# A change to a kernel

A Trainium2 kernel in raw Bass. Each change is traced through the code before it is run; then its result is given, and at the end why.

## The inputs

From the reference program:

~~~python
kernel_name = 'mk_flamingo_gated_d2_seqx_r4_350b77'
~~~

The reference program's inputs, by name, type and shape:

~~~text
x: float32 [8, 112, 256]
ctx_1024: float32 [8, 375, 256]
g_xattn: float32 [2]
g_ffn: float32 [2]
L0_xattn_gamma_x: float32 [256]
L0_xattn_beta_x: float32 [256]
L0_xattn_gamma_l: float32 [256]
L0_xattn_beta_l: float32 [256]
L0_xattn_Wq: float32 [256, 512]
L0_xattn_Wkv: float32 [256, 1024]
L0_xattn_Wo: float32 [512, 256]
L0_ffn_gate_w: float32 [256, 8]
L0_ffn_bias: float32 [8]
L0_ffn_up_w: float32 [8, 256, 1024]
L0_ffn_up_b: float32 [8, 1024]
L0_ffn_down_w: float32 [8, 1024, 256]
L0_ffn_down_b: float32 [8, 256]
L0_ffn_sw_up: float32 [256, 1024]
L0_ffn_sb_up: float32 [1024]
L0_ffn_sw_down: float32 [1024, 256]
L0_ffn_sb_down: float32 [256]
L1_xattn_Wq: float32 [256, 256]
L1_xattn_bq: float32 [256]
L1_xattn_Wk: float32 [256, 256]
L1_xattn_bk: float32 [256]
L1_xattn_Wv: float32 [256, 256]
L1_xattn_bv: float32 [256]
L1_xattn_Wo: float32 [256, 256]
L1_xattn_bo: float32 [256]
L1_ffn_sim_matrix: float32 [256, 16]
L1_ffn_gates: float32 [16]
L1_ffn_q_proj: float32 [16, 256, 64]
L1_ffn_k_proj: float32 [16, 256, 64]
L1_ffn_v_proj: float32 [16, 256, 64]
L1_ffn_o_proj: float32 [16, 64, 256]
~~~

## The kernel

This version passes the check below. Parts that the changes do not touch are left out, as marked.

~~~python
from contextlib import ExitStack
import numpy as np
import concourse.bass as bass
from concourse import mybir
F32 = mybir.dt.float32
F32R = mybir.dt.float32r
ALU = mybir.AluOpType
ACT = mybir.ActivationFunctionType
AX = mybir.AxisListType.X
P = 128
B, TQ, D = 8, 112, 256
TK = 375
TOK = B * TQ
KC = D // P
CR = TK // 3
H0, DH0 = 8, 64
NK0 = TK + TQ
KP0 = 122
NKP0 = 4 * KP0
E0, FF = 8, 1024
FM = FF // P
SLOT = P
NTILE = (2 * TOK - E0) // SLOT + E0
# ... lines 24 to 27 left out
def positive(v):
    return not isinstance(v, int) or v > 0
def hold(eng, waits_seen):
    eng.sem_inc(waits_seen, 1)
def build(nc, a, out, xs, ys):
    ctx = ExitStack()
    with ctx:
        def sb(name, shape, dt=F32):
            return ctx.enter_context(nc.sbuf_tensor(name, shape, dt))
        def sem(name):
            return ctx.enter_context(nc.semaphore(name))
        ps = ctx.enter_context(nc.psum_tensor("ps", [P, 8, 512], F32))
# ... lines 40 to 46 stand in the diff
        ones = sb("ones", [P, P])
        mhalf = sb("mhalf", [P, 32])
        phalf = sb("phalf", [P, 32])
        x = sb("x", [TQ, B, D])
        xn = sb("xn", [TQ, B, D])
        xnT = sb("xnT", [P, KC, TOK])
        OT = sb("OT", [P, 4, TOK])
        gate = sb("gate", [P, 4])
        tgate = sb("tgate", [P, 4])
# ... lines 56 to 62 left out
        rinv = sb("rinv", [P, 4])
        wbuf0 = sb("wbuf0", [P, 2 * FM * D])
        acc = sb("acc", [TQ, B, D])
# ... lines 66 to 74 left out
        before = sb("before", [TQ, TQ])
# ... lines 76 to 95 left out
        gates = sb("gates", [P, E1])
        sgate = sb("sgate", [P, E1])
# ... lines 98 to 112 left out
        def layout(start, *shapes):
            views, at = [], start
            for shape in shapes:
                n = int(np.prod(shape[1:]))
                names = " ".join("abcd"[:len(shape) - 1])
                v = arena[0:shape[0], at:at + n].rearrange(
                    f"p ({names}) -> p {names}", **dict(zip("abcd", shape[1:])))
                views.append(v)
# ... lines 121 to 132 stand in the diff
        qm_0 = OT[:, 2:4, :].rearrange("p c q -> p (c q)").rearrange("p (h q) -> p h q", h=H1)
        vm, qm = (vm_0, vm_1), (qm_0, qm_1)
        NEAR = 5
        near = wbuf0[:, 0:NEAR * KC * TK].rearrange("p (b c k) -> p b c k", b=NEAR, c=KC)
        (far,) = layout(19024, [P, B - NEAR, KC, TK])
        (wqkv,) = layout(ARENA - 6144, [P, KC, E1, 3 * DH2])
# ... lines 139 to 157 left out
        s_const, s_x, s_w0, s_small, s_w1, s_wF = (sem(n) for n in (
            "consts_loaded", "x_loaded", "w_l0_loaded", "small_loaded", "w_l1_loaded", "w_l1ffn_loaded"))
        s_cx = [sem("ctx_loaded_even"), sem("ctx_loaded_odd")]
        s_fill = sem("constants_made")
        s_seen = sem("waits_seen")
        s_tanh = sem("gates_tanh")
        s_stat, s_rstd, s_xn = sem("stats_done"), sem("rstd_done"), sem("xn_done")
        s_xt, s_xte = sem("xn_transposed"), sem("xnT_ready")
        s_op = sem("outproj_done")
# ... lines 167 to 177 stand in the diff
        s_rTe = sem("l1_inversesT_ready")
        s_res1, s_stat1, s_rstd1, s_sq1, s_glog, s_glogd = (sem("l1_rows_" + n) for n in (
            "added", "stats", "rstd", "squared", "gating_products", "gating_taken"))
# ... lines 181 to 187 left out
        s_zero, s_mask, s_rank, s_idx, s_own = (sem(n) for n in (
# ... lines 189 to 203 left out
        s_sge, s_sgz = sem("gates_exp"), sem("gates_loaded")
# ... lines 205 to 212 left out
        def _(sp):
            def ctx_load(n, dst, p):
                sp.dma_start(dst[p], a["ctx"][n, :, :].rearrange("(p t) d -> p t d", t=3)).then_inc(s_cx[p], 16)
            sp.dma_start(x[:, :, :], a["x"].rearrange("b q d -> q b d")).then_inc(s_x, 16)
# ... lines 217 to 224 stand in the diff
            ctx_load(1, cx, 1)
            sp.dma_start(wo, a["wo"].rearrange("(c p) n -> p c n", p=P)).then_inc(s_w0, 16)
            small = [
                (gate[:, :], a["gate"].rearrange("(a n) -> a n", a=1).broadcast_to([P, 4])),
# ... lines 229 to 239 left out
                (gates[:, :], a["gates"].rearrange("(a n) -> a n", a=1).broadcast_to([P, E1])),
            ]
            for dst, src in small:
                sp.dma_start(dst, src).then_inc(s_small, 16)
            assert len(small) == N_SMALL
            sp.dma_start(sw_u, a["sw_up"].rearrange("(c p) n -> p c n", p=P)).then_inc(s_shw, 16)
# ... lines 246 to 259 stand in the diff
                             a["down_w"][e, :, :].rearrange("(m p) n -> p m n", p=P)).then_inc(s_wd, 16)
            def e_up_load(i):
# ... lines 262 to 266 left out
            def e_rows_load(i):
                if i >= 3:
                    sp.wait_ge(s_xgt, i - 2)
                sp.dma_start(xg[:, i % 3, :], xs[i * SLOT:(i + 1) * SLOT, :]).then_inc(s_xg[i % 3], 16)
# ... lines 271 to 301 left out
        def _(pool):
            pool.memset(ones[:, :], 1.0).then_inc(s_fill, 1)
            pool.memset(mhalf[:, :], -0.5).then_inc(s_fill, 1)
            pool.memset(phalf[:, :], 0.5).then_inc(s_fill, 1)
            pool.memset(kvin_0[:, :, NK0:NKP0], 0.0).then_inc(s_fill, 1)
            pool.memset(kvin_1[:, :, NK0:NKP0], 0.0).then_inc(s_fill, 1)
            pool.memset(probs[:, :, NK0:NKP0], 0.0).then_inc(s_fill, 1)
            pool.memset(wtok[:, :, E0:E0 + 1], 1.0).then_inc(s_fill, 1)
            pool.memset(acc[:, :, :], 0.0).then_inc(s_fill, 1)
            pool.wait_ge(s_fill, N_FILL)
            chain = [0]
            def link(ins):
                chain[0] += 1
                ins.then_inc(s_link_p, 1)
                pool.wait_ge(s_link_p, chain[0])
# ... lines 317 to 320 left out
            def ctx_norm(n, p, late=False):
                pool.wait_ge(s_cstat, n + 1)
                hold(pool, s_seen)
                pool.tensor_scalar(vepsc[:, :], mvc[:, :, 1], EPS, None, ALU.add).then_inc(s_crstd, 1)
                pool.wait_ge(s_crstd, 2 * n + 1)
                pool.tensor_tensor(rstdc[:, :], vepsc[:, :], mhalf[0:CR, 0:3], ALU.pow).then_inc(s_crstd, 1)
                pool.wait_ge(s_crstd, 2 * n + 2)
                if positive(n - 1):
                    pool.wait_ge(L0["t1"], (n - 1) * KC)
# ... lines 330 to 333 left out
                ins.then_inc(s_hat, 1)
            def latents(n, p):
                if positive(n - 1):
                    pool.wait_ge(L0["v"], (n - 1) * 4)
                pool.tensor_copy(kvin[p][:, :, TK:NK0], xnT[:, :, bass.ds(n * TQ, TQ)]).then_inc(s_lat, 1)
# ... lines 339 to 357 left out
            pool.wait_ge(s_zero, 16 * 3)
# ... lines 359 to 386 left out
            pool.memset(vm_0[:, :, :, :], 0.0).then_inc(s_fill, 1)
            pair_rstd(2)
            pool.memset(vm_1[:, :, :, :], 0.0).then_inc(s_fill, 1)
            pair_rstd(3)
            def spread(n):
                pool.wait_ge(s_kve, 4 * n + 4)
                if n == 0:
                    pool.wait_ge(s_fill, N_FILL + 2)
                if n >= 2:
                    pool.wait_ge(L1["pv"], (n - 1) * 4)
                src = vc[:, n].rearrange("p j (g o d) -> p j g o d", o=2, d=DH1)
# ... lines 398 to 411 left out
            def q_heads(n):
                if n >= 2:
                    pool.wait_ge(L1["s"], (n - 1) * H1)
                for c in range(KC):
                    pool.wait_ge(s_qt, n * KC + c + 1)
                    pool.tensor_tensor(qm[n % 2][:, 8 * c:8 * c + 8, :],
                                       qt[:, c, :].unsqueeze(1).broadcast_to([P, 8, TQ]),
                                       headmask[:, :].unsqueeze(2).broadcast_to([P, 8, TQ]), ALU.mult).then_inc(L1["qe"], 1)
# ... lines 420 to 443 left out
        def _(act):
            def xnT_out(k, scale, bias):
                for t in range(B):
                    act.wait_ge(s_xt, k * B + t + 1)
                    for c in range(KC):
                        src = ps[:, t, c * TQ:(c + 1) * TQ]
# ... lines 450 to 456 left out
            act.wait_ge(s_const, 16 * N_CONST)
            def l0_t1(n, p):
                for c in range(KC):
                    act.wait_ge(L0["t1"], n * KC + c + 1)
                    if c == 0 and positive(n - 1):
                        act.wait_ge(L0["v"], (n - 1) * 4)
# ... lines 463 to 475 stand in the diff
                    act.wait_ge(L0["pv"], (n - 1) * H0 // 2)
                act.activation(v0[p][:, j, :], ps[0:KP0, l0_bank("v", n, j), :], ACT.Copy).then_inc(L0["ve"], 1)
            def l0_exp(n, h):
                g = n * H0 + h
                act.wait_ge(L0["max"], g + 1)
                if positive(g - 3):
                    act.wait_ge(L0["pt"], g - 3)
                act.activation(probs[:, h % 4, 0:NK0], ps[0:TQ, h % 2, 0:NK0], ACT.Exp, bias=negmax[0:TQ, h % 2:h % 2 + 1],
                               accum_out=rsum[0:TQ, h % 4:h % 4 + 1]).then_inc(L0["exp"], 1)
            def l0_pt(g):
                act.wait_ge(L0["pt"], g + 1)
                if g > 3:
                    act.wait_ge(L0["pv"], (g - 4) // 2 + 1)
                act.activation(pT[:, g % 4, :], ps[0:KP0, 2 + g % 2, 0:4 * TQ], ACT.Copy).then_inc(L0["pte"], 1)
            def l0_ot(n):
                act.wait_ge(L0["pv"], (n + 1) * H0 // 2)
                if n >= 2:
                    act.wait_ge(s_op, n - 1)
                act.activation(ot0[:, n % 2], ps[:, 4, 0:4 * TQ].rearrange("p (c q) -> p c q", c=4),
                               ACT.Copy).then_inc(L0["ote"], 1)
            def l0_x(n):
                act.wait_ge(s_xt, B + n + 1)
                act.activation(xnT[:, :, n * TQ:(n + 1) * TQ],
                               ps[:, l0_bank("x", n, 0), 0:KC * TQ].rearrange("p (c q) -> p c q", c=KC), ACT.Copy)\
                   .then_inc(s_xte, 1)
            def l0_r(n):
# ... lines 502 to 536 stand in the diff
                half, m = u // FM, u % FM
                act.wait_ge(s_up, u + 1)
                if u >= 4:
                    act.wait_ge(s_down, u - 3)
                act.activation(hs[:, u % 4, :], ps[:, u % 2, 0:4 * TQ], ACT.Gelu, bias=upb[:, m:m + 1]).then_inc(s_gelu, 1)
            l0_x(6)
# ... lines 543 to 551 left out
            act.activation(wT[:, 0:4 * TQ], ps[0:E0 + 1, 7, 0:4 * TQ], ACT.Copy).then_inc(s_wte, 1)
            for u in range(FM, 2 * FM):
                sh_gelu(u)
                if u == FM + 2:
                    act.wait_ge(s_wt, 2)
                    act.activation(wT[:, 4 * TQ:], ps[0:E0 + 1, 7, 0:4 * TQ], ACT.Copy).then_inc(s_wte, 1)
# ... lines 558 to 567 left out
            def kv_out(n):
                for k in range(KC):
                    act.wait_ge(s_kv, 4 * n + k + 1)
                    act.activation(kT[:, n, k, :], ps[:, k, 0:TK], ACT.Identity, bias=b1[:, 1, k:k + 1]).then_inc(s_kve, 1)
                act.wait_ge(s_kv, 4 * n + 3)
                act.activation(vc[:, n, 0:2, :].rearrange("p j d -> p (j d)"), ps[0:CR, 2, :], ACT.Copy).then_inc(s_kve, 1)
                act.wait_ge(s_kv, 4 * n + 4)
                act.activation(vc[:, n, 2, :], ps[0:CR, 3, 0:D], ACT.Copy).then_inc(s_kve, 1)
            def rowsT_out(t):
                act.wait_ge(s_xt, 2 * B + t + 1)
                act.activation(xnT[:, :, t * TQ:(t + 1) * TQ], ps[:, 4 + t % 2 * (t < B - 1), 0:KC * TQ].rearrange("p (c q) -> p c q", c=KC),
                               ACT.Copy).then_inc(s_xte, 1)
# ... lines 580 to 584 left out
            def l1_exp(n, h):
                g = n * H1 + h
                act.wait_ge(L1["max"], g + 1)
                if positive(g - 3):
                    act.wait_ge(L1["pt"], g - 3)
                if h == 0 and n >= 2:
                    act.wait_ge(s_rall, n - 1)
                act.activation(probs1[:, h % 4, :], ps[0:TQ, S_BANKS[h % 4], 0:TK], ACT.Exp, bias=negmax[0:TQ, h % 4:h % 4 + 1],
                               accum_out=rsum1[:, n % 2, HEADS[h]:HEADS[h] + 1]).then_inc(L1["exp"], 1)
            def l1_pt(g):
                act.wait_ge(L1["pt"], g + 1)
                if g >= 8:
                    act.wait_ge(L1["pv"], g // 4 - 1)
                act.activation(pT1[:, g % 8, :], ps[0:CR, 2, 0:3 * TQ], ACT.Copy).then_inc(s_pta, 1)
            def l1_x(n):
                act.wait_ge(s_xt, 3 * B + n + 1)
                act.activation(xnT[:, :, n * TQ:(n + 1) * TQ], ps[:, 5, 0:KC * TQ].rearrange("p (c q) -> p c q", c=KC),
                               ACT.Copy).then_inc(s_xte, 1)
# ... lines 603 to 605 left out
            def gate_exp(k):
                lo, hi = (0, GA * E1) if k == 0 else (GA * E1, B * E1)
                act.wait_ge(s_gz, k + 1)
                act.activation(g1[:, 2, lo:hi], g1[:, 1, lo:hi], ACT.Exp).then_inc(s_gexp, 1)
# ... lines 610 to 623 left out
            def f_att(n, step):
# ... lines 625 to 628 left out
                if step == 2:
                    act.wait_ge(s_nm, n + 1)
                    act.activation(pr2, scm, ACT.Exp, bias=am[:, 0:1], accum_out=am[:, 1:2]).then_inc(s_ex, 1)
                if step == 4:
                    act.wait_ge(s_p2, n + 1)
                    act.activation(pT2, ps[0:TQ, 6, 0:TQ], ACT.Copy).then_inc(s_p2e, 1)
# ... lines 635 to 645 left out
        def _(dve):
            chain = [0]
            def link(ins):
                chain[0] += 1
                ins.then_inc(s_link_v, 1)
                dve.wait_ge(s_link_v, chain[0])
            def ctx_stats(n, p):
                dve.wait_ge(s_cx[p], (n // 2 + 1) * 16 if isinstance(n, int) else n * 8 + (8 if p else 16))
                if positive(n):
                    dve.wait_ge(s_hat, n)
                for t in range(3):
                    ins = dve.bn_stats(st6c[:, t, :], cx[p][:, t, :])
                    ins.then_inc(s_cst, 1)
                dve.wait_ge(s_cst, n * 3 + 3)
                hold(dve, s_seen)
                for t in range(3):
                    ins = dve.bn_aggr(mvc[:, t, :], st6c[:, t, :])
                ins.then_inc(s_cstat, 1)
# ... lines 664 to 680 left out
            def residual(k, g, bias):
                dve.wait_ge(s_tanh, 1)
                for t in range(B):
                    dve.wait_ge(s_op, k * B + t + 1)
                    src = ps[0:TQ, t, 0:D]
                    if bias is not None:
                        link(dve.tensor_tensor(xn[:, t, :], src, bias[0:TQ, :], ALU.add))
                        src = xn[:, t, :]
                    ins = dve.scalar_tensor_tensor(x[:, t, :], src, tgate[0:TQ, g:g + 1], x[:, t, :], ALU.mult, ALU.add)
                link(ins)
            dve.wait_ge(s_fill, N_FILL)
            ctx_stats(0, 0)
            dve.wait_ge(s_x, 16)
            tile_stats(x)
            tile_norm(0, x, last=False)
            tile_stats(xn)
# ... lines 697 to 713 stand in the diff
                   .then_inc(L["max"], 1)
            def l1_max(n, h):
                dve.wait_ge(L1["s"], n * H1 + h + 1)
                dve.tensor_reduce(negmax[0:TQ, h % 4:h % 4 + 1], ps[0:TQ, S_BANKS[h % 4], 0:TK], AX, ALU.max, negate=True)\
                   .then_inc(L1["max"], 1)
            def softmax_norm(L, g, h, buf, n):
                dve.wait_ge(L["exp"], g + 1)
                r = h % 4
                dve.reciprocal(rinv[0:TQ, r:r + 1], rsum[0:TQ, r:r + 1]).then_inc(L["rinv"], 1)
                dve.wait_ge(L["rinv"], g + 1)
                dve.tensor_scalar(buf[:, r, 0:n], buf[:, r, 0:n], rinv[0:TQ, r:r + 1], None, ALU.mult)\
                   .then_inc(L["norm"], 1)
            def l0_rows(n):
                if n == 0:
                    dve.wait_ge(s_tanh, 1)
                dve.wait_ge(s_op, n + 1)
                dve.scalar_tensor_tensor(x[:, n, :], ps[0:TQ, l0_bank("o", n, 0), 0:D], tgate[0:TQ, 0:1], x[:, n, :],
                                         ALU.mult, ALU.add).then_inc(s_res, 1)
                dve.wait_ge(s_res, n + 1)
                link(dve.bn_stats(st6[:, n, :], x[:, n, :]))
                dve.bn_aggr(mv[:, n, :], st6[:, n, :]).then_inc(s_bstat, 1)
            def l0_norm(n):
                dve.wait_ge(s_brstd, n + 1)
                dve.tensor_scalar(xn[:, n, :], x[:, n, :], mv[:, n, 0:1], rstd[:, n:n + 1], ALU.subtract, ALU.mult)\
                   .then_inc(s_xn, 1)
            def l0_logits(n):
                if n == 0:
                    dve.wait_ge(s_small, 16 * N_SMALL)
# ... lines 742 to 767 stand in the diff
            l0_norm(7)
            l0_logits(7)
# ... lines 770 to 789 left out
            dve.tensor_tensor(rt[:, 9, :], rt[:, 4, :], rt[:, 7, :], ALU.add).then_inc(s_mask, 1)
# ... lines 791 to 819 left out
            dve.wait_ge(s_zero, 16 * 3)
            def sh_take(half):
                dve.wait_ge(s_down, (half + 1) * FM)
# ... lines 823 to 838 left out
            def e_take(i):
# ... lines 840 to 842 left out
                dve.tensor_copy(yo[:, i % 2, :], ps[:, 4 + i % 2, 0:D]).then_inc(s_ye, 1)
# ... lines 844 to 884 left out
            def l1_q(n, p):
                dve.wait_ge(L1["q"], (n + 1) * KC)
# ... lines 887 to 891 left out
                if n == 0:
                    dve.wait_ge(s_qt, KC)
                    for c in range(KC):
                        for r in (0, 1):
                            rows = slice(64 * r, 64 * r + 64)
# ... lines 897 to 970 left out
            def l1_ot(n):
# ... lines 972 to 975 left out
                dve.tensor_tensor(OT[:, 0:KC, n * TQ:(n + 1) * TQ], ps[:, 4, 0:KC * TQ].rearrange("p (c q) -> p c q", c=KC),
                                  rinvT[:, :].rearrange("p (c q) -> p c q", c=KC), ALU.mult).then_inc(L1["ote"], 1)
# ... lines 978 to 1008 left out
            def f_mix(n, p, g):
# ... lines 1010 to 1012 left out
                for o, m in ((0, mix0), (1, mix1)):
                    src = ps[0:TQ, g % 4, o * 192:o * 192 + 192]
# ... lines 1015 to 1022 left out
                if g == 7:
                    dve.wait_ge(s_mx, n * 8 + 8)
                    dve.tensor_tensor(qkv[:, p, :], mix0, mix1, ALU.add).then_inc(s_qkv, 1)
# ... lines 1026 to 1072 left out
        def _(pe):
# ... lines 1074 to 1081 left out
            pe.wait_ge(s_const, 16 * N_CONST)
            def l0_t1(n, p):
                pe.wait_ge(s_hat, n + 1)
                for c in range(KC):
                    bank = l0_bank_free("t1", n, c)
                    for t in range(3):
                        ins = T(ps[:, bank, t * CR:(t + 1) * CR], hat[p][:, t, c * P:(c + 1) * P], CR)
                    ins.then_inc(L0["t1"], 1)
            def l0_bank_free(kind, n, j):
                i = L0_SEQ.index((kind, n, j))
                if i >= 3:
                    was, m, k = L0_SEQ[i - 3]
                    if was == "o":
                        pe.wait_ge(s_res, m + 1)
                    elif was == "x":
# ... lines 1097 to 1114 stand in the diff
                    bank = l0_bank_free(kind, n, j)
                    for c in range(KC):
                        if kind == "k":
                            ins = pe.matmul(ps[:, bank, 0:NK0], wkv[:, c, j * P:(j + 1) * P], kvin[p][:, c, 0:NK0],
                                            start=(c == 0), stop=(c == KC - 1))
                        else:
                            ins = pe.matmul(ps[0:KP0, bank, :], kvin[p][:, c, j * KP0:(j + 1) * KP0],
                                            wkv[:, c, 512:1024], start=(c == 0), stop=(c == KC - 1))
                    ins.then_inc(L0[kind], 1)
            def l0_o(n):
                pe.wait_ge(L0["ote"], n + 1)
                bank = l0_bank_free("o", n, 0)
                for c in range(4):
                    ins = pe.matmul(ps[0:TQ, bank, 0:D], ot0[:, n % 2, c, :], wo[:, c, :], start=(c == 0), stop=(c == 3))
                ins.then_inc(s_op, 1)
            def l0_x(n):
                pe.wait_ge(s_xn, B + n + 1)
                bank = l0_bank_free("x", n, 0)
                for c in range(KC):
                    ins = T(ps[:, bank, c * TQ:(c + 1) * TQ], xn[:, n, c * P:(c + 1) * P], TQ)
                ins.then_inc(s_xt, 1)
            def l0_r(n):
                if n == 0:
                    pe.wait_ge(s_small, 16 * N_SMALL)
                pe.wait_ge(s_xte, B + n + 1)
                bank = l0_bank_free("r", n, 0)
                for c in range(KC):
# ... lines 1142 to 1156 stand in the diff
                    pe.wait_ge(L0["pte"], g - 1)
                for j in range(4):
                    ins = T(ps[0:KP0, 2 + h % 2, j * TQ:(j + 1) * TQ], probs[:, h % 4, j * KP0:(j + 1) * KP0], TQ)
                ins.then_inc(L0["pt"], 1)
            def l0_pv(n, h):
                p, g = n % 2, n * H0 + h
                pe.wait_ge(L0["pte"], g + 2)
                if h == 0:
                    pe.wait_ge(L0["ve"], (n + 1) * 4)
                    if n:
                        pe.wait_ge(L0["ote"], n)
                for j in range(4):
                    for k in (0, 1):
                        ins = pe.matmul(ps[64 * k:64 * k + 64, 4, (h // 2) * TQ:(h // 2 + 1) * TQ],
                                        v0[p][:, j, (h + k) * DH0:(h + k + 1) * DH0],
# ... lines 1172 to 1210 stand in the diff
                    pe.wait_ge(s_gelu, u - 1)
                for c in range(KC):
                    ins = pe.matmul(ps[:, u % 2, 0:4 * TQ], sw_u[:, c, m * P:(m + 1) * P],
                                    xnT[:, c, half * 4 * TQ:(half + 1) * 4 * TQ], start=(c == 0), stop=(c == KC - 1))
                ins.then_inc(s_up, 1)
            def sh_down(u):
                half, m = u // FM, u % FM
                pe.wait_ge(s_gelu, u + 1)
                if m == FM - 1:
                    pe.wait_ge(s_wte, half + 1)
# ... lines 1221 to 1249 left out
            pe.wait_ge(L0["exp"], B * H0)
# ... lines 1251 to 1255 left out
            pe.wait_ge(L0["pte"], B * H0)
# ... lines 1257 to 1315 left out
            def kv(n):
                src = near[:, n] if n < NEAR else far[:, n - NEAR]
# ... lines 1318 to 1365 left out
            def l1_s(n, p, u):
# ... lines 1367 to 1371 left out
                for r in (0, 1):
                    h = HEADS[2 * u + r]
                    pe.matmul(ps[0:TQ, S_BANKS[(2 * u + r) % 4], 0:TK], qm[p][64 * r:64 * r + 64, h, :],
                              kT[64 * r:64 * r + 64, n, h // 8, :], start=True, stop=True,
                              tile_position=(64 * r, 0)).then_inc(L1["s"], 1)
# ... lines 1377 to 1468 left out
            pe.wait_ge(L1["exp"], B * H1)
# ... lines 1470 to 1519 left out
            for n in range(1, B):
                for g in range(8):
                    f_qkv(n, n % 2, g)
                    if n == 1 and g == 0:
                        l1_g(7)
                        pe.wait_ge(s_glogd, B)
                        pe.wait_ge(L1["ote"], B)
                    f_att(n - 1, (n - 1) % 2, g)
            for g in range(8):
                f_att(7, 1, g)
                if g in (1, 2, 4, 5):
# ... lines 1531 to 1561 stand in the diff
    c = {"ident": np.eye(P, dtype=np.float32)}
    inv = (1.0 / np.float32(10000.0) ** (np.arange(0, DH0, 2, dtype=np.float32) / np.float32(DH0))).astype(np.float32)
# ... lines 1564 to 1573 stand in the diff
    c["lower"] = np.tile((SLOT * np.tril(np.ones((E0, E0), np.float32), -1)).reshape(1, -1), (TQ, 1))
    c["edges"] = np.tile(SLOT * np.arange(7, dtype=np.float32), (TQ, 1))
    c["firsts"] = SLOT * np.arange(NTILE, dtype=np.float32)[None, :]
    c["causal"] = np.where(np.arange(TQ)[None, :] <= np.arange(TQ)[:, None], 0.0, -3e38).astype(np.float32)
    return c
def kernel(**inputs):
    import concourse.bacc as bacc
    from concourse.bass_utils import run_bass_kernel_spmd
# ... lines 1582 to 1591 stand in the diff
        "down_w": i["L0_ffn_down_w"], "down_b": i["L0_ffn_down_b"], "sw_up": i["L0_ffn_sw_up"],
        "upb": np.concatenate([i["L0_ffn_sb_up"], i["L0_ffn_up_b"].reshape(-1)]).reshape((E0 + 1) * FM, P).T,
        "sw_down": i["L0_ffn_sw_down"], "sb_down": i["L0_ffn_sb_down"],
        "w1q": i["L1_xattn_Wq"].T, "w1k": i["L1_xattn_Wk"].T, "w1v": i["L1_xattn_Wv"].T, "w1o": i["L1_xattn_Wo"].T,
        "bqk": np.concatenate([chunks(i["L1_xattn_" + n]) for n in ("bq", "bk")], 1), "bv": i["L1_xattn_bv"],
        "ctxT": i["ctx_1024"].transpose(0, 2, 1), "bo": i["L1_xattn_bo"], "sim": i["L1_ffn_sim_matrix"], "gates": i["L1_ffn_gates"],
# ... lines 1598 to 1606 left out
    xs = nc.dram_tensor("slot_rows", (NTILE * SLOT, D), F32).ap()
# ... lines 1608 to 1611 left out
~~~

## The check

Each version is built for the chip and then run in the instruction-level simulator with its race detector on. The run must end, and the outputs must be finite and agree with the reference within bounds. A version can fail by a data race, a semaphore race, a deadlock, NaN or inf, wrong values, a read of memory that it has not written, or a refusal by the build. The simulator fills memory that was never written with NaN and refuses most reads of bytes that still belong to an earlier tile. The race detector takes semaphore waits and drains, with what follows from them, as order. Queue order serves between TensorE's matmuls and transposes, except in the row-tile case below; on another engine it does not order a compute instruction's write after an earlier compute instruction's read, whatever the distance. It also counts as data races, when nothing orders them, two engines on one PSUM bank and 32-partition quadrant, reads included; two matmuls from different row tiles of one tiling mode into one bank and quadrant; and two Pool instructions in which different Q7 cores both read or both write the same 16 partitions, the cores being counted from each operand's start partition. A wait on an engine's compute instruction covers its earlier compute instructions. Most reads of SBUF or PSUM bytes last written under another tensor's name are refused, padding included.

## Change 1, to the kernel above

~~~diff
--- before.py
+++ after.py
@@ -40,7 +40,6 @@
         ident = sb("ident", [P, P])
         cos_t = sb("cos_t", [P, NK0])
         sin_t = sb("sin_t", [P, NK0])
-        qsign = sb("qsign", [P, 1])
         headmask = sb("headmask", [P, 8])
         iota = sb("iota", [P, 16])
         causal = sb("causal", [TQ, TQ])
@@ -121,12 +120,14 @@
                 at += n
             assert at <= ARENA, at
             return views
-        (wq, wkv, wo, cx_0, cx_1, hat_0, hat_1, kvin_0, kvin_1, kaug_0, kaug_1, v_0, v_1, qa_0, qa_1, probs, pT,
-         ) = layout(0, [P, KC, H0, P], [P, KC, 1024], [P, 4, D], [CR, 3, D], [CR, 3, D],
-                    [CR, 3, D], [CR, 3, D], [P, KC, NKP0], [P, KC, NKP0], [P, H0, NKP0], [P, H0, NKP0],
-                    [KP0, 4, 512], [KP0, 4, 512], [P, H0, TQ], [P, H0, TQ], [TQ, 4, NKP0], [KP0, 4, 4 * TQ])
-        cx, hat, kvin, kaug = (cx_0, cx_1), (hat_0, hat_1), (kvin_0, kvin_1), (kaug_0, kaug_1)
-        v0, qaug = (v_0, v_1), (qa_0, qa_1)
+        (wq, wkv, wo, cx_0, cx_1, hat_0, hat_1, kvin_0, kvin_1, kr, kraw_0, kraw_1, ksw_0, ksw_1, v_0, v_1, qa_0, qa_1,
+         probs, pT,
+         ) = layout(0, [P, KC, H0 * DH0], [P, KC, 1024], [P, 4, D], [CR, 3, D], [CR, 3, D],
+                    [CR, 3, D], [CR, 3, D], [P, KC, NKP0], [P, KC, NKP0], [P, 4, NKP0], [P, NKP0], [P, NKP0],
+                    [P, NKP0], [P, NKP0], [KP0, 4, 512], [KP0, 4, 512], [P, 4, TQ], [P, 4, TQ], [TQ, 4, NKP0],
+                    [KP0, 4, 4 * TQ])
+        cx, hat, kvin = (cx_0, cx_1), (hat_0, hat_1), (kvin_0, kvin_1)
+        kraw, ksw, v0, qh = (kraw_0, kraw_1), (ksw_0, ksw_1), (v_0, v_1), (qa_0, qa_1)
         (kT, vc, vm_0, vm_1, qt, qm_1, probs1, pT1,
          ) = layout(0, [P, B, KC, TK], [CR, B, 3, D], [CR, 3, H1, 32], [CR, 3, H1, 32], [P, KC, TQ],
                     [P, H1, TQ], [TQ, 4, TK], [CR, 8, 3 * TQ])
@@ -167,11 +168,11 @@
         s_cst, s_cstat, s_crstd, s_hat, s_lat = (sem(n) for n in (
             "ctx_partial_stats", "ctx_stats", "ctx_rstd", "ctx_normed", "latents_in"))
         s_link_v, s_link_p, s_link_a = sem("vector_chain"), sem("pool_chain"), sem("scalar_chain")
-        def ring(tag):
-            return {n: sem(f"{tag}_{n}") for n in (
-                "t1", "q", "k", "v", "t1e", "qe", "ke", "ve", "s", "max", "exp", "rinv",
-                "norm", "pt", "pte", "pv", "ote")}
-        L0, L1 = ring("l0"), ring("l1")
+        def ring(tag, names):
+            return {n: sem(f"{tag}_{n}") for n in names.split()}
+        L0 = ring("l0", "t1 q k v t1e qe ke ve s max exp rinv norm pt pte pv ote")
+        s_kraw, s_ksw = sem("l0_k_copied"), sem("l0_k_halves_swapped")
+        L1 = ring("l1", "q qe s max exp pt pv ote")
         s_qt = sem("l1_q_biased")
         s_pta, s_ptv = sem("l1_pT_even_ready"), sem("l1_pT_odd_ready")
         s_rall, s_rw1, s_rT = sem("l1_sums_inverted"), sem("l1_inverses_spread"), sem("l1_inverses_transposed")
@@ -217,8 +218,7 @@
             ctx_load(0, cx, 0)
             sp.dma_start(ident[:, :], a["ident"]).then_inc(s_const, 16)
             sp.dma_start(affine[:, :, :].rearrange("p a c -> p (a c)"), a["affine"]).then_inc(s_const, 16)
-            sp.dma_start(qsign[:, :], a["qsign"]).then_inc(s_const, 16)
-            sp.dma_start(wq, a["wq"].rearrange("(c p) h m -> p c h m", p=P)).then_inc(s_w0, 16)
+            sp.dma_start(wq, a["wq"].rearrange("(c p) n -> p c n", p=P)).then_inc(s_w0, 16)
             sp.dma_start(cos_t[:, :], a["cos"]).then_inc(s_const, 16)
             sp.dma_start(sin_t[:, :], a["sin"]).then_inc(s_const, 16)
             sp.dma_start(wkv, a["wkv"].rearrange("(c p) n -> p c n", p=P)).then_inc(s_w0, 16)
@@ -246,14 +246,23 @@
             sp.dma_start(sw_d, a["sw_down"].rearrange("(m p) n -> p m n", p=P)).then_inc(s_shw, 16)
             for k, name in enumerate(("w1q", "w1k", "w1v", "w1o")):
                 sp.dma_start(w1[:, k], a[name].rearrange("(c p) n -> p c n", p=P)).then_inc(s_w1, 16)
-            with sp.Fori(0, 3) as i:
-                for p in (0, 1):
-                    sp.wait_ge(s_hat, i * 2 + p + 1)
-                    ctx_load(i * 2 + p + 2, cx, p)
-            sp.wait_ge(s_fill, N_FILL)
-            for k in range(3):
-                sp.dma_start(xs[k * B * TQ:(k + 1) * B * TQ, :].rearrange("(t p) d -> p t d", p=TQ), acc[:, :, :])\
-                  .then_inc(s_zero, 16)
+            def clear_slots():
+                sp.wait_ge(s_fill, N_FILL)
+                for k in range(3):
+                    sp.dma_start(xs[k * B * TQ:(k + 1) * B * TQ, :].rearrange("(t p) d -> p t d", p=TQ), acc[:, :, :])\
+                      .then_inc(s_zero, 16)
+            for n in range(B):
+                for m in range(4):
+                    i = 4 * n + m
+                    if m == 1 and n + 2 < B:
+                        sp.wait_ge(s_hat, n + 1)
+                        ctx_load(n + 2, cx, n % 2)
+                    sp.wait_ge(s_kraw, i + 1)
+                    for at in (0, 32, 64, 96):
+                        sp.dma_start(ksw[i % 2][at:at + 32, 0:NK0], kraw[i % 2][at ^ 32:(at ^ 32) + 32, 0:NK0])\
+                          .then_inc(s_ksw, 16)
+                if n == 2:
+                    clear_slots()
             sp.wait_ge(s_op, B)
             for e in range(E0):
                 sp.dma_start(wd[:, e, :].rearrange("p (m n) -> p m n", m=FM),
@@ -463,13 +472,17 @@
                     act.activation(kvin[p][:, c, 0:TK], ps[:, l0_bank("t1", n, c), 0:TK], ACT.Identity,
                                    scale=affine[:, 0, c:c + 1], bias=affine[:, 1, c:c + 1]).then_inc(L0["t1e"], 1)
             def l0_q(n, p):
-                for k in range(2):
-                    act.wait_ge(L0["q"], n * 2 + k + 1)
-                    if k == 0 and positive(n - 1):
-                        act.wait_ge(L0["s"], (n - 1) * H0)
-                    bank = l0_bank("q", n, k)
-                    act.activation(qaug[p][:, 4 * k:4 * k + 4, :].rearrange("p h q -> p (h q)"),
-                                   ps[:, bank, 0:4 * TQ], ACT.Copy, scale=qsign[:, 0:1]).then_inc(L0["qe"], 1)
+                act.wait_ge(L0["q"], n + 1)
+                if positive(n - 1):
+                    act.wait_ge(L0["s"], (n - 1) * H0)
+                act.activation(qh[p].rearrange("p h q -> p (h q)"), ps[:, l0_bank("q", n, 0), 0:4 * TQ], ACT.Copy, scale=0.125)\
+                   .then_inc(L0["qe"], 1)
+            def l0_k(n, m):
+                i = 4 * n + m
+                act.wait_ge(L0["k"], i + 1)
+                if i >= 2:
+                    act.wait_ge(L0["ke"], i - 1)
+                act.activation(kraw[i % 2][:, 0:NK0], ps[:, l0_bank("k", n, m), 0:NK0], ACT.Copy).then_inc(s_kraw, 1)
             def l0_v(n, p, j):
                 act.wait_ge(L0["v"], n * 4 + j + 1)
                 if j == 0 and positive(n - 1):
@@ -502,35 +515,42 @@
                 act.wait_ge(s_rz, n + 1)
                 act.activation(rt[:, 1, n * E0:(n + 1) * E0], rt[:, 0, n * E0:(n + 1) * E0], ACT.Exp, scale=-1.0)\
                    .then_inc(s_rexp, 1)
-            def l0_batch(n, p, nxt):
-                for h in range(H0):
-                    l0_exp(n, h)
-                    if n >= 2 and h == 1:
-                        l0_x(n - 2)
-                    if n >= 2 and h == 5:
-                        l0_r(n - 2)
-                    if n == 0 and h == 6:
-                        act.wait_ge(s_small, 16 * N_SMALL)
-                        act.activation(tgate[:, :], gate[:, :], ACT.Tanh).then_inc(s_tanh, 1)
-                        act.activation(sgate[:, :], gates[:, :], ACT.Exp, scale=-1.0).then_inc(s_sge, 1)
-                    if nxt:
-                        if h == 2:
-                            l0_t1(n + 1, 1 - p)
-                        if h == 3:
-                            l0_q(n + 1, 1 - p)
-                        if h >= 4:
-                            l0_v(n + 1, 1 - p, h - 4)
-                    if h >= 2 or n:
-                        l0_pt(n * H0 + h - 2)
-                    if h == 4 and n:
-                        l0_ot(n - 1)
+            def l0_step(n, u):
+                g, p, q = n * H0 + 2 * u, n % 2, (n + 1) % 2
+                l0_exp(n, 2 * u)
+                if g:
+                    l0_pt(g - 2)
+                if n and u == 1:
+                    l0_ot(n - 1)
+                l0_exp(n, 2 * u + 1)
+                if g:
+                    l0_pt(g - 1)
+                if n == 0 and u == 3:
+                    act.wait_ge(s_small, 16 * N_SMALL)
+                    act.activation(tgate[:, :], gate[:, :], ACT.Tanh).then_inc(s_tanh, 1)
+                    act.activation(sgate[:, :], gates[:, :], ACT.Exp, scale=-1.0).then_inc(s_sge, 1)
+                if u < 2:
+                    l0_k(n, u + 2)
+                    l0_v(n, p, u + 2)
+                elif n + 1 < B:
+                    if u == 2:
+                        l0_t1(n + 1, q)
+                        l0_q(n + 1, q)
+                    l0_k(n + 1, u - 2)
+                    l0_v(n + 1, q, u - 2)
+                if n >= 2 and u == 1:
+                    l0_x(n - 2)
+                if n >= 2 and u == 3:
+                    l0_r(n - 2)
             l0_t1(0, 0)
             xnT_out(0, 2, 3)
             l0_q(0, 0)
-            for j in range(4):
+            for j in (0, 1):
+                l0_k(0, j)
                 l0_v(0, 0, j)
             for n in range(B):
-                l0_batch(n, n % 2, n + 1 < B)
+                for u in range(H0 // 2):
+                    l0_step(n, u)
             l0_pt(8 * H0 - 2)
             l0_pt(8 * H0 - 1)
             def sh_gelu(u):
@@ -697,17 +717,16 @@
             tile_norm(1, xn)
             ctx_stats(1, 1)
             dve.wait_ge(s_const, 16 * N_CONST)
-            def l0_k(n, p, m):
-                dve.wait_ge(L0["k"], n * 4 + m + 1)
-                if m == 0 and positive(n - 1):
-                    dve.wait_ge(L0["s"], (n - 1) * H0)
-                bank = l0_bank("k", n, m)
-                for half in (0, 1):
-                    src = ps[64 * half:64 * half + 64, bank, 0:NK0]
-                    h = 2 * m + half
-                    dve.tensor_tensor(kaug[p][0:64, h, 0:NK0], src, cos_t[64 * half:64 * half + 64, :], ALU.mult)
-                    ins = dve.tensor_tensor(kaug[p][64:128, h, 0:NK0], src, sin_t[64 * half:64 * half + 64, :], ALU.mult)
-                ins.then_inc(L0["ke"], 1)
+            def l0_rope(n, m):
+                i = 4 * n + m
+                dve.wait_ge(s_kraw, i + 1)
+                if n:
+                    dve.wait_ge(L0["s"], (n - 1) * H0 + 2 * m + 2)
+                k, w = kr[:, m, 0:NK0], ksw[i % 2][:, 0:NK0]
+                link(dve.tensor_tensor(k, kraw[i % 2][:, 0:NK0], cos_t[:, :], ALU.mult))
+                dve.wait_ge(s_ksw, 64 * (i + 1))
+                link(dve.tensor_tensor(w, w, sin_t[:, :], ALU.mult))
+                dve.tensor_tensor(k, k, w, ALU.add).then_inc(L0["ke"], 1)
             def softmax_max(L, g, h, n):
                 dve.wait_ge(L["s"], g + 1)
                 dve.tensor_reduce(negmax[0:TQ, h % 2:h % 2 + 1], ps[0:TQ, h % 2, 0:n], AX, ALU.max, negate=True)\
@@ -742,26 +761,28 @@
                 dve.wait_ge(s_rlog, n + 1)
                 dve.tensor_tensor(rt[:, 0, n * E0:(n + 1) * E0], ps[0:TQ, l0_bank("r", n, 0), 0:E0], gbias[0:TQ, :],
                                   ALU.add).then_inc(s_rz, 1)
-            def l0_batch(n, p, nxt, stats):
-                for h in range(H0):
-                    softmax_max(L0, n * H0 + h, h, NK0)
-                    if n >= 2 and h == 4:
-                        l0_logits(n - 2)
-                    if nxt and h >= 4:
-                        l0_k(n + 1, 1 - p, h - 4)
-                    if h >= 1 or positive(n):
-                        softmax_norm(L0, n * H0 + h - 1, (h - 1) % 8, probs, NKP0)
-                    if stats and h == 2:
-                        ctx_stats(n + 2, p)
-                    if n >= 2 and h == 0:
-                        l0_norm(n - 2)
-                    if n and h == 6:
-                        l0_rows(n - 1)
-            for m in range(4):
-                l0_k(0, 0, m)
+            def l0_step(n, u):
+                g = n * H0 + 2 * u
+                softmax_max(L0, g, 2 * u, NK0)
+                softmax_max(L0, g + 1, 2 * u + 1, NK0)
+                if u < 3:
+                    l0_rope(n, u + 1)
+                elif n + 1 < B:
+                    l0_rope(n + 1, 0)
+                softmax_norm(L0, g, 2 * u, probs, NKP0)
+                if n and u == 3:
+                    l0_rows(n - 1)
+                softmax_norm(L0, g + 1, 2 * u + 1, probs, NKP0)
+                if n >= 2 and u == 0:
+                    l0_norm(n - 2)
+                if n + 2 < B and u == 1:
+                    ctx_stats(n + 2, n % 2)
+                if n >= 2 and u == 2:
+                    l0_logits(n - 2)
+            l0_rope(0, 0)
             for n in range(B):
-                l0_batch(n, n % 2, n + 1 < B, n + 2 < B)
-            softmax_norm(L0, 8 * H0 - 1, 7, probs, NKP0)
+                for u in range(H0 // 2):
+                    l0_step(n, u)
             l0_norm(6)
             l0_logits(6)
             l0_rows(7)
@@ -1097,18 +1118,19 @@
                         pe.wait_ge(s_xte, B + m + 1)
                     elif was == "r":
                         pe.wait_ge(s_rz, m + 1)
+                    elif was == "k":
+                        pe.wait_ge(s_kraw, 4 * m + k + 1)
                     else:
                         pe.wait_ge(L0[was + "e"], m * L0_PER[was] + k + 1)
                 return 5 + i % 3
             def l0_q(n, p):
                 pe.wait_ge(s_lat, n + 1)
-                for k in range(2):
-                    bank = l0_bank_free("q", n, k)
-                    for h in range(4):
-                        for c in range(KC):
-                            ins = pe.matmul(ps[:, bank, h * TQ:(h + 1) * TQ], wq[:, c, 4 * k + h, :],
-                                            kvin[p][:, c, TK:NK0], start=(c == 0), stop=(c == KC - 1))
-                    ins.then_inc(L0["q"], 1)
+                bank = l0_bank_free("q", n, 0)
+                for m in range(4):
+                    for c in range(KC):
+                        ins = pe.matmul(ps[:, bank, m * TQ:(m + 1) * TQ], wq[:, c, m * P:(m + 1) * P],
+                                        kvin[p][:, c, TK:NK0], start=(c == 0), stop=(c == KC - 1))
+                ins.then_inc(L0["q"], 1)
             def l0_kv(n, p, j):
                 pe.wait_ge(L0["t1e"], (n + 1) * KC)
                 for kind in ("k", "v"):
@@ -1142,15 +1164,17 @@
                     ins = pe.matmul(ps[0:TQ, bank, 0:E0], xnT[:, c, n * TQ:(n + 1) * TQ], gw[:, c, :],
                                     start=(c == 0), stop=(c == KC - 1))
                 ins.then_inc(s_rlog, 1)
-            def l0_s(n, p, h):
-                g = n * H0 + h
-                if h == 0:
-                    pe.wait_ge(L0["qe"], (n + 1) * 2)
-                    pe.wait_ge(L0["ke"], (n + 1) * 4)
-                if positive(g - 1):
-                    pe.wait_ge(L0["exp"], g - 1)
-                pe.matmul(ps[0:TQ, h % 2, 0:NK0], qaug[p][:, h, :], kaug[p][:, h, 0:NK0], start=True, stop=True)\
-                  .then_inc(L0["s"], 1)
+            def l0_s(n, p, u):
+                g = n * H0 + 2 * u
+                if u == 0:
+                    pe.wait_ge(L0["qe"], n + 1)
+                pe.wait_ge(L0["ke"], 4 * n + u + 1)
+                if g:
+                    pe.wait_ge(L0["exp"], g)
+                for r in (0, 1):
+                    rows = slice(64 * r, 64 * r + 64)
+                    pe.matmul(ps[0:TQ, r, 0:NK0], qh[p][rows, u, :], kr[rows, u, 0:NK0], start=True, stop=True,
+                              tile_position=(64 * r, 0)).then_inc(L0["s"], 1)
             def l0_pt(g, h):
                 pe.wait_ge(L0["norm"], g + 1)
                 if positive(g - 1):
@@ -1172,39 +1196,41 @@
                                         pT[:, (g + k) % 4, j * TQ:(j + 1) * TQ], start=(j == 0), stop=(j == 3),
                                         tile_position=(0, 64 * k))
                 ins.then_inc(L0["pv"], 1)
-            def l0_batch(n, p, nxt):
-                for h in range(H0):
-                    l0_s(n, p, h)
-                    if n >= 2 and h == 1:
-                        l0_x(n - 2)
-                    if nxt:
-                        if h == 2:
-                            l0_t1(n + 1, 1 - p)
-                        if h == 3:
-                            l0_q(n + 1, 1 - p)
-                    if n >= 2 and h == 4:
-                        l0_r(n - 2)
-                    if nxt and h >= 4:
-                        l0_kv(n + 1, 1 - p, h - 4)
-                    if n and h == 5:
-                        l0_o(n - 1)
-                    if h >= 2 or n:
-                        l0_pt(n * H0 + h - 2, (h - 2) % 8)
-                    if h % 2 == 0:
-                        if h >= 4:
-                            l0_pv(n, h - 4)
-                        elif n:
-                            l0_pv(n - 1, h + 4)
+            def l0_step(n, u):
+                g, p, q = n * H0 + 2 * u, n % 2, (n + 1) % 2
+                l0_s(n, p, u)
+                if u >= 2:
+                    l0_pv(n, 2 * u - 4)
+                elif n:
+                    l0_pv(n - 1, 2 * u + 4)
+                if g:
+                    l0_pt(g - 2, (g - 2) % H0)
+                    l0_pt(g - 1, (g - 1) % H0)
+                if n and u == 3:
+                    l0_o(n - 1)
+                if u < 2:
+                    l0_kv(n, p, u + 2)
+                elif n + 1 < B:
+                    if u == 2:
+                        l0_t1(n + 1, q)
+                        l0_q(n + 1, q)
+                if n >= 2 and u == 2:
+                    l0_r(n - 2)
+                if u >= 2 and n + 1 < B:
+                    l0_kv(n + 1, q, u - 2)
+                if n >= 2 and u == 1:
+                    l0_x(n - 2)
             l0_t1(0, 0)
             pe.wait_ge(L0["t1e"], KC)
             xn_T(0, 0)
             pe.wait_ge(s_xte, B)
             pe.wait_ge(s_w0, 16 * N_W0)
             l0_q(0, 0)
-            for j in range(4):
-                l0_kv(0, 0, j)
+            l0_kv(0, 0, 0)
+            l0_kv(0, 0, 1)
             for n in range(B):
-                l0_batch(n, n % 2, n + 1 < B)
+                for u in range(H0 // 2):
+                    l0_step(n, u)
             def sh_up(u):
                 half, m = u // FM, u % FM
                 if u >= 2:
@@ -1531,31 +1557,35 @@
                     f_out((1, 2, 4, 5).index(g))
             for t in range(4, B):
                 f_out(t)
-N_CONST, N_W0, N_SMALL, N_FILL = 5, 3, 18, 8
+N_CONST, N_W0, N_SMALL, N_FILL = 4, 3, 18, 8
 L1_ROWS = ((), (), (0,), (1, 2), (3, 4), (5, 6), (7,), ())
 HEADS = [8 * c + 2 * i + o for c in range(2) for o in range(2) for i in (0, 2, 1, 3)]
 S_BANKS = (0, 1, 6, 7)
 def l0_sequence():
     seq = []
-    def rows(n, into):
-        seq.extend(("t1", n, c) for c in range(2))
-        seq.extend(("q", n, k) for k in range(2))
-        for j in range(4):
-            if j == 0 and into >= 2:
-                seq.append(("r", into - 2, 0))
-            seq.extend((("k", n, j), ("v", n, j)))
-            if j == 1 and into >= 1:
-                seq.append(("o", into - 1, 0))
-    rows(0, -1)
+    def begin(n):
+        return ("t1", n, 0), ("t1", n, 1), ("q", n, 0)
+    def pair(n, j):
+        return ("k", n, j), ("v", n, j)
+    seq.extend(begin(0) + pair(0, 0) + pair(0, 1))
     for n in range(B):
+        seq.extend(pair(n, 2) + pair(n, 3))
         if n >= 2:
             seq.append(("x", n - 2, 0))
         if n + 1 < B:
-            rows(n + 1, n)
-    seq.extend((("r", 5, 0), ("o", 6, 0), ("x", 6, 0), ("r", 6, 0), ("o", 7, 0), ("x", 7, 0), ("r", 7, 0)))
+            seq.extend(begin(n + 1))
+        if n >= 2:
+            seq.append(("r", n - 2, 0))
+        if n + 1 < B:
+            seq.extend(pair(n + 1, 0))
+        if n:
+            seq.append(("o", n - 1, 0))
+        if n + 1 < B:
+            seq.extend(pair(n + 1, 1))
+    seq.extend((("x", 6, 0), ("r", 6, 0), ("o", 7, 0), ("x", 7, 0), ("r", 7, 0)))
     return seq
 L0_SEQ = l0_sequence()
-L0_PER = {"t1": 2, "q": 2, "k": 4, "v": 4}
+L0_PER = {"t1": 2, "q": 1, "v": 4}
 def l0_bank(kind, n, j):
     return 5 + L0_SEQ.index((kind, n, j)) % 3
 def constants():
@@ -1564,10 +1594,8 @@
     pos = (3 * np.arange(CR)[None, :] + np.arange(3)[:, None]).reshape(-1).astype(np.float32)
     angle = (pos[None, :] * inv[np.arange(P) % 32][:, None]).astype(np.float32)
     c["cos"] = np.concatenate([np.cos(angle), np.ones((P, TQ), np.float32)], 1).astype(np.float32)
-    c["sin"] = np.concatenate([np.sin(angle), np.zeros((P, TQ), np.float32)], 1).astype(np.float32)
-    sign = np.full((P, 1), 0.125, np.float32)
-    sign[96:] = -0.125
-    c["qsign"] = sign
+    sign = np.where(np.arange(P) % 64 < 32, -1.0, 1.0).astype(np.float32)[:, None]
+    c["sin"] = np.concatenate([sign * np.sin(angle), np.zeros((P, TQ), np.float32)], 1).astype(np.float32)
     c["headmask"] = (np.arange(P)[:, None] // DH1 == np.arange(8)[None, :]).astype(np.float32)
     c["iota"] = np.tile(np.arange(16, dtype=np.float32), (P, 1))
     c["before"] = np.triu(np.ones((TQ, TQ), np.float32), 1)
@@ -1582,10 +1610,9 @@
     i = {k: np.asarray(v) for k, v in inputs.items()}
     def chunks(v):
         return v.reshape(KC, P).T
-    wq = i["L0_xattn_Wq"].reshape(D, H0, DH0)
     arrays = {
         "x": i["x"], "ctx": i["ctx_1024"], "gate": np.concatenate([i["g_xattn"], i["g_ffn"]]),
-        "wq": np.concatenate([wq, wq[:, :, 32:], wq[:, :, :32]], axis=2),
+        "wq": i["L0_xattn_Wq"],
         "wkv": i["L0_xattn_Wkv"], "wo": i["L0_xattn_Wo"],
         "affine": np.concatenate([chunks(i["L0_xattn_" + n]) for n in ("gamma_x", "beta_x", "gamma_l", "beta_l")], 1),
         "gate_w": i["L0_ffn_gate_w"], "rbias": i["L0_ffn_bias"], "up_w": i["L0_ffn_up_w"],
~~~

### Trace

1. The hunks, in order.
- `qsign` is dropped. The layout replaces `kaug` by `kr` [P,4,NKP0], `kraw` x2 and `ksw` x2; `wq` and `qa` halve.
- `ring` takes names; `s_kraw` and `s_ksw` are new; L1 keeps "q qe s max exp pv pt ote".
- SP: the qsign load is gone, and the Fori becomes an unrolled loop with ctx loads, swap DMAs and `clear_slots`.
- ACT: `l0_q` issues once, `l0_k` is new, and `l0_step` replaces the batch.
- DVE: `l0_rope` replaces `l0_k`, and `l0_step` is new.
- PE: bank-free case "k", `l0_q`, row-tiled `l0_s`, and `l0_step`.
- Tail: N_CONST 4, new `l0_sequence`, L0_PER, signed sin, plain wq.

2. Constants. The const loads printed are ident, affine, cos and sin, with qsign removed, so 5 becomes 4. N_W0 stays at wq, wkv, wo = 3. L1 names used in printed lines: q, qe, s, max, exp, pt, pv, ote. All are present.

3. Space, per-partition floats. Old: wq 2048, qaug 2·896, kaug 2·8·488 = 7808, total 11648. New: wq 1024, qh 2·448 = 896, kr 1952, kraw and ksw 4·488 = 1952, total 5824. It shrinks. Later layouts begin at the same arena offsets, so what shifts is which L0 tile lies under which later one. Everything is one `arena` tensor, so names do not change.

4. Rope maths. `ksw[at:at+32]` takes `kraw[at^32 ...]`: 0←32, 32←0, 64←96, 96←64. Then k·cos + swap·sin with sign −1 for p%64<32 gives k1·cos − k2·sin and k2·cos + k1·sin. The old form was q·(k cos) plus swapped q·(k sin), with rows 96..127 negated. Those rows held q's first half against the k second half times sin: −q1·k2·sin. The same product results. Latent columns have cos 1 and sin 0. Scale 0.125 stays on the q copy. wq column m*128 is head 2m on rows 0-63 and 2m+1 on 64-127, and K column j*128 likewise. Values agree.

5. Bank sequence against PE order. Sequence for n=0: t1,t1,q,k0,v0,k1,v1, then k2,v2,k3,v3, begin(1), pair(1,0), pair(1,1). PE step(0,0): `l0_kv(0,0,2)`; u=1: kv 3; u=2: t1(1), q(1), kv(1,0); u=3: kv(1,1). Matches. For n=2: u=0 kv2; u=1 kv3, then `l0_x(0)`; u=2 t1, q, `l0_r(0)`, kv(3,0); u=3 `l0_o(1)`, kv(3,1). The sequence has x, begin, r, pair0, o, pair1. Matches. For n=7: pairs, x5, r5, o6, then x6,r6,o7,x7,r7 in the tail. The tail PE lines are left out, but the old list ended o6,x6,r6,o7,x7,r7, with the same tail.

6. Is a bank freed by its real reader? "k" waits `s_kraw` 4m+k+1, the ACT copy. "q" waits qe at m·1+1. "v" uses ve, "t1" t1e. The PE bank waits come three entries later: k2 at index 7 waits index 4 = v0, done by ACT before the loop. k(1,0) at index 14 (t1 11,12; q 13) waits t1(1,0); fine.

7. Could ACT and PE deadlock? ACT step(0,0): exp(0,0) needs max, s0, ke≥1. Rope(0,0) needs kraw 1, done before the loop, and ksw 64, from SP. SP needs `s_kraw` only at i=0. At i=1, `s_hat`≥1 precedes it, from Pool. Then kraw 2 is done pre-loop: `i >= 2` does not apply. ACT l0_k(0,2): needs ke≥1, rope(0,0), done. PE kv(0,2) follows l0_s(0,0) and has no block. DVE step(0,0): maxes 0,1, then rope(0,1) needs kraw 2 and ksw 128, then norm 0 needs exp 1. ACT exp(0,1) needs max 2. Fine. PE step(0,1): `l0_s` waits ke≥2 and exp≥2, then pt(0), pt(1). pt needs norm 2. DVE after rope(0,1) does norms. ACT step(0,1): exp(2), pt(0): PE pt(0) precedes. l0_k(0,3): i=3, ke≥2, met. DVE step(0,1): max 2,3; rope(0,2) needs kraw 3, made in ACT step(0,0). Closed.

8. Middle trip, n=1,u=0. ACT: exp(8), pt(6), exp(9), pt(7), k(1,2) with i=6, ke≥5: rope(1,0) sits in DVE step(0,3) and needs kraw 5, issued in ACT step(0,2). Rope(1,0) also waits `L0["s"]` ≥ 2, met. Rope(1,1) in step(1,0) needs s≥4 and kraw 6, from ACT step(0,3). `l0_pt(g)` on PE waits pte≥g−1. PE step(1,0): s, pv(0,4): pte≥6; ACT pt 4,5 came in step(0,3). Then pt 6,7. ACT pt(6) waits pv≥(2)//2+1 = 2; pv(0,2) is in PE step(0,3). Closed. pv(0,6) comes in step(1,1), `l0_ot(0)` in ACT step(1,1) after pt(8) and before pt(9).

9. Does ACT's order there lock? PE step(1,1): s(10,11) needs exp≥10 and ke≥6; pv(0,6) needs pte≥8, from ACT step(1,0). ote waits pv≥4: satisfied. pv(1,0) is in PE step(1,2) and waits ote≥1. exp(g) waits pt≥g−3: exp(10) needs pt 7, PE step(1,0); exp(11) needs pt 8, same step. Closed. exp(9) in ACT step(1,0) needs pt 6, PE step(0,3), closed.

10. l0_rows(n−1) in DVE step(n,3) waits op≥n: PE `l0_o` at u=3 follows pt(g−2),pt(g−1), whose norms are in DVE step(n,2); its bank waits the entry three before. For n=2, o(1) follows r(0),k(3,0),v(3,0), so it waits r(0): `s_rz`, set by `l0_logits(0)` in DVE step(2,2). Closed. v(3,1) waits o(1) by `s_res`≥2, DVE step(2,3), placed after norm g, which needs only exp. ACT v(3,1) is after both exps. Closed. k(n,2) of n=3 follows o? Order o,k1,v1,k2: k2 waits o(1), closed.

11. x and r. x(0) in PE step(2,1) needs `s_xn`≥9, DVE step(2,0) norm(0), needing Pool brstd; and ACT's l0_x(0) is last in step(2,1). t1(3,0) waits pair entries. r(0) in PE step(2,2) waits xte≥9. DVE logits in step(2,2) waits rlog; PE reaches r after t1(3), q(3), needing hat(3) and `s_lat` 4. hat(3) needs cstat 4 from DVE ctx_stats(3) in step(1,1), with ctx load(3) from SP.

12. SP order. At n=1,m=1: `s_hat`≥2, ctx_load(3) before the i=5 swap. hat(1) comes from ctx_stats(1), pre-loop; Pool's wait for n−1=0 does not apply. At n=2: hat(2), then t1 consumption: Pool waits t1≥2. `s_hat` 3 needs ctx_stats(2) in DVE step(0,1), whose load is at SP i=1. clear_slots waits only fills.

13. Race on `s_ksw`. Four DMAs of each i add 64, all on one semaphore. Can i+1's increments fill `64*(i+1)`? Swap i+1 waits only `s_kraw`≥i+2. 
 Swap i+1 is issued once `s_kraw` ≥ i+2. `l0_k` for i+1 waits only `L0["ke"]` ≥ i, which is rope i−1, not rope i. For i=0 there is no guard: kraw 0 and 1 are both copied before the loop. At m=1 the wait `s_hat` ≥ 1 concerns ctx only. So swaps 0 and 1 (eight DMAs, 128 increments) may be in flight while DVE sits in `dve.wait_ge(s_ksw, 64 * (i + 1))` at 64. The Trainium skill, DMA: Bandwidth & Descriptors, states that engines finish independently, that DMAs on one queue do not complete in order, and that two in-flight DMAs sharing a semaphore can let a wait pass before the earlier one lands. Early increments of swap 1 can make up the 64.

14. Does any chain hold SP back until swap i is seen? The ke of rope i gates l0_k(i+2), thus swap i+2. That leaves one swap of overlap at every i whose kraw copy precedes rope i. For i=1, kraw 2 needs rope 0 only, so swaps 1 and 2 overlap likewise. By contrast `s_cx` is split in two, and each half's next load waits `s_hat`; `s_xg[i % 3]` is per slot; `s_const`, `s_w0`, `s_small` and `s_zero` are awaited at totals. The suspicion stands.

15. Remaining accesses. The `ksw` overwrite by swap i+2 follows ke ≥ i+1, which covers the in-place multiply. `kr[:, m]` rewrites wait for both score matmuls of the prior batch. `l0_s` row tiles write separate banks 0 and 1, after exp ≥ g, which covers the maxes too. `negmax` slot h%2 is rewritten after s, which waited for exp. The padding of `kr`, `kraw` and `ksw` beyond NK0 is never read; `qh` is written whole. The rope's SBUF operand pairs start at partition 0 together.

16. Weighing: values, banks and order of issue hold up, and no cycle was found. The one fault is the shared `s_ksw` count, present from the first rope. A race detector should report that the wait at 64 can be met by increments of different swaps; stale `ksw` data would be its consequence. The forecast is a semaphore race.

Verdict before the run: it fails with a semaphore race (chance of passing: 9 in 100).

### Result

The version failed with a semaphore race.

~~~text
SemaphoreRace: DVE (I-3299) waits for semaphore $143 l0_k_halves_swapped >= 64, which can be met by SP (I-87) (incremented it to 16), SP (I-88) (incremented it to 32), SP (I-89) (incremented it to 48), SP (I-90) (incremented it to 64) and also by SP (I-89) (incremented it to 48), SP (I-90) (incremented it to 64), SP (I-94) (incremented it to 80), SP (I-95) (incremented it to 96): on hardware the wait may pass after either.
~~~

## Trying a fix

Step 13: DVE's wait on `l0_k_halves_swapped` >= 64 is rope 0's; SP I-87 to I-90 are swap 0, I-94 and I-95 belong to swap 1. One semaphore per `ksw` buffer cures it: swap i+2 already follows rope i through `L0["ke"]` and `s_kraw`.

~~~diff
--- before.py
+++ after.py
@@ -172,5 +172,6 @@
             return {n: sem(f"{tag}_{n}") for n in names.split()}
         L0 = ring("l0", "t1 q k v t1e qe ke ve s max exp rinv norm pt pte pv ote")
-        s_kraw, s_ksw = sem("l0_k_copied"), sem("l0_k_halves_swapped")
+        s_kraw = sem("l0_k_copied")
+        s_ksw = [sem("l0_k_swapped_even"), sem("l0_k_swapped_odd")]
         L1 = ring("l1", "q qe s max exp pt pv ote")
         s_qt = sem("l1_q_biased")
@@ -261,5 +262,5 @@
                     for at in (0, 32, 64, 96):
                         sp.dma_start(ksw[i % 2][at:at + 32, 0:NK0], kraw[i % 2][at ^ 32:(at ^ 32) + 32, 0:NK0])\
-                          .then_inc(s_ksw, 16)
+                          .then_inc(s_ksw[i % 2], 16)
                 if n == 2:
                     clear_slots()
@@ -725,5 +726,5 @@
                 k, w = kr[:, m, 0:NK0], ksw[i % 2][:, 0:NK0]
                 link(dve.tensor_tensor(k, kraw[i % 2][:, 0:NK0], cos_t[:, :], ALU.mult))
-                dve.wait_ge(s_ksw, 64 * (i + 1))
+                dve.wait_ge(s_ksw[i % 2], 64 * (i // 2 + 1))
                 link(dve.tensor_tensor(w, w, sin_t[:, :], ALU.mult))
                 dve.tensor_tensor(k, k, w, ALU.add).then_inc(L0["ke"], 1)
~~~

Swap i brings its own semaphore to exactly 64 * (i // 2 + 1), and the next four increments there come from swap i+2, which follows rope i's wait. The added risks are one more semaphore and the parity count, both small. What stays open is a second fault behind the first, likeliest where later layouts lie over shifted tiles and the guarding waits are left out. A pass is the likelier end. Chance of passing: 83 in 100.

The patched version passed the check.

The pass confirms that one count per `ksw` half removes the race under this check, and it bears out the conclusions of the space, bank and deadlock steps; the patched version was not run on a chip. It cures the fault and gives up nothing: swap `i+1` may still be in flight during rope `i`'s wait, and no wait was added, only one semaphore. The printed lines show no other place to mend.

## Why change 1 failed

The rule that decides the case is that an increment which a wait did not count must be ordered after the wait, or after the increments it counted. The Trainium skill's DMA page asks for one semaphore per in-flight slot. Before the change no swap DMA existed: DVE built `kaug` straight from PSUM. A chip is exposed too: the page reports stale reads on trn2 from two in-flight DMAs sharing a semaphore.

The trace in hindsight. The forecast was right and by the true cause. Steps 13 and 14 decided it.

One statement is false. Step 10: "v(3,1) waits o(1) by `s_res`≥2". The sequence there is r(0), k(3,0), v(3,0), o(1), k(3,1), v(3,1), and three back from v(3,1) is v(3,0), through `L0["ve"]` ≥ 13. It is k(3,2) that waits o(1), as the step's last sentence says of k(n,2). The conclusion of no cycle is unaffected.

Step 5 rested on a tail whose PE lines are left out. The trace named no second fault, and the patched version's pass showed none.

To carry over. When DMAs for several buffers count on one semaphore, check whether a later buffer's DMAs can be issued both before the consumer has passed its wait and before all the increments that the wait counts have arrived. If they can, and the wait is not for the total, give each buffer its own semaphore, or add a wait that orders the later DMAs after one of the two.
